# A change to a kernel

A Trainium2 kernel in Tile for eight cores. Each change is traced through the code before it is run; then its result is given, and at the end why.

## The inputs

From the reference program:

~~~python
kernel_name = 'mk_xattn_ffn_d1_seqx_r4_37f202'
~~~

The reference program's inputs, by name, type and shape, before any split over the cores:

~~~text
x: bfloat16 [8, 112, 256]
ctx_1024: bfloat16 [8, 375, 256]
L0_ffn_gate_w: bfloat16 [256, 8]
L0_ffn_w1: bfloat16 [8, 256, 1024]
L0_ffn_b1: bfloat16 [8, 1024]
L0_ffn_w2: bfloat16 [8, 1024, 256]
L0_ffn_b2: bfloat16 [8, 256]
~~~

## The kernel

This version passes the check below.

~~~python
from concourse import mybir
from concourse.replica_groups import CoreAddress, get_dma_mask_from_physical, logical_to_physical_core_id
F32 = mybir.dt.float32
F16 = mybir.dt.float16
BF = mybir.dt.bfloat16
U32 = mybir.dt.uint32
I32 = mybir.dt.int32
ACTF = mybir.ActivationFunctionType
OP = mybir.AluOpType
AX = mybir.AxisListType
T, D, V, E, FF = 112, 256, 375, 8, 1024
NB, JB = 3, 16
VP, VJ = 125, 3
G = E + 1
EPS = 1e-5
NARM = 512
ALL8 = ("core_a", "core_b", "hbm")
def input_shard_spec():
    return {
        "x": (ALL8, None, None),
        "ctx_1024": (ALL8, None, None),
        "L0_ffn_w1": (ALL8, None, None),
        "L0_ffn_b1": (ALL8, None),
        "L0_ffn_w2": (ALL8, None, None),
        "L0_ffn_b2": (ALL8, None),
    }
def peer_masks(chip, node):
    phys = [logical_to_physical_core_id(8 * chip + r, node) for r in range(8)]
    return [get_dma_mask_from_physical(phys[r], phys[0]) for r in range(1, 8)]
def kernel(tc, ins, outs):
    nc = tc.nc
    x_in, ctx_in = ins["x"], ins["ctx_1024"]
    gw_in = ins["L0_ffn_gate_w"]
    w1_in, b1_in, w2_in, b2_in = (ins["L0_ffn_" + n] for n in ("w1", "b1", "w2", "b2"))
    out = outs[0]
    pe, dve, act, pool = nc.tensor, nc.vector, nc.scalar, nc.gpsimd
    with (
        tc.sbuf_pool(name="sb", bufs=1) as sb,
        tc.psum_pool(name="psH", bufs=3) as psH,
        tc.psum_pool(name="psY", bufs=3) as psY,
        tc.psum_pool(name="psC", bufs=1) as psC,
    ):
        recv = sb.tile([128, E, 2, NB, JB], BF, name="recv")
        yr = [sb.tile([128, D], BF, name=f"yr{i}") for i in range(NB)]
        every = sb.tile([T, E, D], BF, name="every")
        shared = [recv[:], *[t[:] for t in yr], every[:]]
        def dummies(n, cols=512):
            d_ps = psY.tile([128, 512], F32, name="d_ps", tag="y")
            for _ in range(n):
                pe.matmul(d_ps[:, :cols], lhsT=zeros[:, :128], rhs=zeros[:, :cols], start=True, stop=True)
        with (
            tc.collective(replica_groups=[list(range(8))], shared_outs=shared, sems=NB + 2) as cc,
            tc.manual_schedule(),
        ):
            ctx = sb.tile([VP, VJ, D], BF, name="ctx")
            nc.sync.dma_start(out=ctx[:], in_=ctx_in[0].rearrange("(p j) d -> p j d", j=VJ))
            x_sb = sb.tile([T, D], BF, name="x_sb")
            nc.scalar.dma_start(out=x_sb[:], in_=x_in[0])
            gw = sb.tile([128, 2, E], BF, name="gw")
            nc.sync.dma_start(out=gw[:], in_=gw_in[:, :].rearrange("(k p) e -> p k e", p=128))
            b1r = sb.tile([8, 128], BF, name="b1r")
            nc.sync.dma_start(out=b1r[:], in_=b1_in[0].rearrange("(c p) -> c p", p=128))
            b2r = sb.tile([1, D], BF, name="b2r")
            nc.sync.dma_start(out=b2r[:], in_=b2_in[:, :])
            w1 = sb.tile([128, 2, FF], BF, name="w1")
            nc.sync.dma_start(out=w1[:], in_=w1_in[0].rearrange("(k p) f -> p k f", p=128))
            w2 = sb.tile([128, 8, D], BF, name="w2")
            nc.sync.dma_start(out=w2[:], in_=w2_in[0].rearrange("(c p) d -> p c d", p=128))
            zeros = sb.tile([128, 512], BF, name="zeros")
            dve.memset(zeros[:], 0.0)
            avg = sb.tile([128, 128], BF, name="avg")
            dve.memset(avg[:], 1.0 / D)
            ident = sb.tile([128, 128], BF, name="ident")
            pool.memset(ident[:], 1.0)
            pool.affine_select(out=ident[:], in_=ident[:], compare_op=OP.is_equal, fill=0.0,
                               base=0, pattern=[[-1, 128]], channel_multiplier=1)
            identh = sb.tile([128, 128], F16, name="identh")
            dve.tensor_copy(out=identh[:], in_=ident[:])
            mhalf = sb.tile([T, 1], F32, name="mhalf")
            dve.memset(mhalf[:], -0.5)
            ones_h = sb.tile([1, 128], F16, name="ones_h")
            dve.memset(ones_h[:], 1.0)
            ones_b = sb.tile([1, 128], BF, name="ones_b")
            dve.memset(ones_b[:], 1.0)
            gch = sb.tile([128, 2, G], F16, name="gch")
            dve.memset(gch[:], 1.0 / D)
            gcl = sb.tile([128, 2, G], F16, name="gcl")
            dve.memset(gcl[:], 0.0)
            utri = sb.tile([T, T], F16, name="utri")
            pool.memset(utri[:], 1.0)
            pool.affine_select(out=utri[:], in_=utri[:], compare_op=OP.is_ge, fill=0.0,
                               base=0, pattern=[[1, T]], channel_multiplier=-1)
            iota_e = sb.tile([T, E], U32, name="iota_e")
            pool.iota(iota_e[:], pattern=[[1, E]], base=0, channel_multiplier=0)
            base_e = sb.tile([1, E], F16, name="base_e")
            pool.iota(base_e[:], pattern=[[128, E]], base=0, channel_multiplier=0,
                      allow_small_or_imprecise_dtypes=True)
            dummies(3)
            st1 = sb.tile([T, 6], F32, name="st1")
            dve.bn_stats(out=st1[:], in_=x_sb[:])
            mv1 = sb.tile([T, 2], F32, name="mv1")
            dve.bn_aggr(out=mv1[:], in_=st1[:])
            xch = sb.tile([T, D], F16, name="xch")
            dve.tensor_scalar(out=xch[:], in0=x_sb[:], scalar1=mv1[:, 0:1], scalar2=None, op0=OP.subtract)
            xcl = sb.tile([T, D], F16, name="xcl")
            dve.scalar_tensor_tensor(out=xcl[:], in0=x_sb[:], scalar=mv1[:, 0:1], in1=xch[:],
                                     op0=OP.subtract, op1=OP.subtract)
            nmx1 = sb.tile([T, 1], F32, name="nmx1")
            rs1 = sb.tile([T, 1], F32, name="rs1")
            pool.tensor_scalar(out=rs1[:], in0=mv1[:, 1:2], scalar1=EPS, scalar2=None, op0=OP.add)
            pool.tensor_tensor(out=rs1[:], in0=rs1[:], in1=mhalf[:], op=OP.pow)
            nrs1 = sb.tile([T, 1], F32, name="nrs1")
            pool.tensor_scalar(out=nrs1[:], in0=rs1[:], scalar1=-1.0, scalar2=None, op0=OP.mult)
            pool.tensor_scalar(out=nmx1[:], in0=mv1[:, 0:1], scalar1=-1.0, scalar2=None, op0=OP.mult)
            iota_s = sb.tile([T, NB, E, JB], F16, name="iota_s")
            pool.iota(iota_s[:], pattern=[[JB, NB], [128, E], [1, JB]], base=1, channel_multiplier=0,
                      allow_small_or_imprecise_dtypes=True)
            ctxT = sb.tile([128, 2, VJ, VP], BF, name="ctxT")
            cps = []
            for k in range(2):
                c_ps = psH.tile([128, VJ, 128], BF, name="c_ps", tag="h")
                for j in range(VJ):
                    pe.transpose(c_ps[:, j, :VP], ctx[:, j, k * 128:(k + 1) * 128], ident[:VP, :VP])
                cps.append(c_ps)
            xh_ps = psC.tile([128, 2, T], F16, name="xh_ps", tag="c0")
            for k in range(2):
                pe.transpose(xh_ps[:, k, :], xch[:, k * 128:(k + 1) * 128], identh[:T, :T])
            xl_ps = psC.tile([128, 2, T], F16, name="xl_ps", tag="c1")
            for k in range(2):
                pe.transpose(xl_ps[:, k, :], xcl[:, k * 128:(k + 1) * 128], identh[:T, :T])
            dve.tensor_copy(out=ctxT[:, 0, :, :], in_=cps[0][:, :, :VP])
            act.copy(out=ctxT[:, 1, :, :], in_=cps[1][:, :, :VP])
            xhT = sb.tile([128, 2, T], F16, name="xhT")
            dve.tensor_copy(out=xhT[:], in_=xh_ps[:])
            xlT = sb.tile([128, 2, T], F16, name="xlT")
            dve.tensor_copy(out=xlT[:], in_=xl_ps[:])
            s_ps = psH.tile([T, VJ, VP], F32, name="s_ps", tag="h")
            for n, (lhs, k) in enumerate(((xhT, 0), (xlT, 0), (xhT, 1), (xlT, 1))):
                pe.matmul(s_ps[:], lhsT=lhs[:, k, :], rhs=ctxT[:, k, :, :], start=(n == 0), stop=(n == 3))
            gm_ps = psY.tile([128, E], F32, name="gm_ps", tag="y")
            for k in range(2):
                pe.matmul(gm_ps[:], lhsT=avg[:], rhs=gw[:, k, :], start=(k == 0), stop=(k == 1))
            gc = sb.tile([128, 2, E], F32, name="gc")
            dve.tensor_tensor(out=gc[:], in0=gw[:], in1=gm_ps[:, None, :].broadcast_to([128, 2, E]), op=OP.subtract)
            dve.tensor_copy(out=gch[:, :, :E], in_=gc[:])
            dve.tensor_tensor(out=gcl[:, :, :E], in0=gc[:], in1=gch[:, :, :E], op=OP.subtract)
            cg_ps = psY.tile([VP, VJ, G], F32, name="cg_ps", tag="y")
            for j in range(VJ):
                for n, (g, k) in enumerate(((gch, 0), (gch, 1), (gcl, 0), (gcl, 1))):
                    pe.matmul(cg_ps[:, j, :], lhsT=ctxT[:, k, j, :], rhs=g[:, k, :], start=(n == 0), stop=(n == 3))
            xg_ps = psY.tile([T, E], F32, name="xg_ps", tag="y")
            terms = [(a, g, k) for a, g in ((xhT, gch), (xhT, gcl), (xlT, gch)) for k in range(2)]
            for n, (a, g, k) in enumerate(terms):
                pe.matmul(xg_ps[:], lhsT=a[:, k, :], rhs=g[:, k, :E], start=(n == 0), stop=(n == 5))
            nmx = sb.tile([T, 1], F32, name="nmx")
            junk = sb.tile([T, VJ, VP], BF, name="junk")
            dve.tensor_scalar(out=junk[:], in0=s_ps[:], scalar1=nrs1[:], scalar2=3.0e38,
                              op0=OP.mult, op1=OP.min, accum_out=nmx[:])
            prob = sb.tile([T, VJ, VP], F16, name="prob")
            ssum = sb.tile([T, 1], F32, name="ssum")
            act.activation(out=prob[:], in_=s_ps[:], func=ACTF.Exp, bias=nmx[:], scale=rs1[:], accum_out=ssum[:])
            cgh = sb.tile([VP, VJ, G], F16, name="cgh")
            dve.tensor_copy(out=cgh[:], in_=cg_ps[:])
            cgl = sb.tile([VP, VJ, G], F16, name="cgl")
            dve.tensor_tensor(out=cgl[:], in0=cg_ps[:], in1=cgh[:], op=OP.subtract)
            xl = sb.tile([T, G], F32, name="xl")
            dve.memset(xl[:, E:G], 0.0)
            dve.tensor_copy(out=xl[:, :E], in_=xg_ps[:])
            pT_ps = psC.tile([VP, VJ, T], F16, name="pT_ps", tag="c0")
            for j in range(VJ):
                pe.transpose(pT_ps[:, j, :], prob[:, j, :], identh[:T, :T])
            rsum = sb.tile([T, 1], F32, name="rsum")
            dve.reciprocal(out=rsum[:], in_=ssum[:])
            dgh = sb.tile([T, T], F16, name="dgh")
            dve.tensor_scalar(out=dgh[:], in0=identh[:T, :T], scalar1=ssum[:], scalar2=None, op0=OP.mult)
            pT = sb.tile([VP, VJ, T], F16, name="pT")
            dve.tensor_copy(out=pT[:], in_=pT_ps[:])
            u_ps = psY.tile([T, D], F32, name="u_ps", tag="y")
            pe.matmul(u_ps[:], lhsT=dgh[:], rhs=x_sb[:], start=True, stop=False)
            for j in range(VJ):
                pe.matmul(u_ps[:], lhsT=pT[:, j, :], rhs=ctx[:, j, :], start=False, stop=(j == VJ - 1))
            lp_ps = psC.tile([T, G], F32, name="lp_ps", tag="c1")
            for n, (g, j) in enumerate([(g, j) for g in (cgh, cgl) for j in range(VJ)]):
                pe.matmul(lp_ps[:], lhsT=pT[:, j, :], rhs=g[:, j, :], start=(n == 0), stop=(n == 5))
            lg = sb.tile([T, G], F32, name="lg")
            dve.scalar_tensor_tensor(out=lg[:], in0=lp_ps[:], scalar=rsum[:], in1=xl[:], op0=OP.mult, op1=OP.add)
            mx8 = sb.tile([T, 8], F32, name="mx8")
            dve.max(out=mx8[:], in_=lg[:, :E])
            d2 = sb.tile([T, 1], F32, name="d2")
            dve.tensor_scalar(out=d2[:], in0=lg[:, E:G], scalar1=lg[:, E:G], scalar2=EPS,
                              op0=OP.mult, op1=OP.subtract)
            m2 = sb.tile([T, 1], F32, name="m2")
            dve.tensor_tensor(out=m2[:], in0=lg[:, E:G], in1=mv1[:, 0:1], op=OP.add)
            ix8 = sb.tile([T, 8], U32, name="ix8")
            dve.max_index(out=ix8[:], in_max=mx8[:], in_values=lg[:, :E])
            oneh = sb.tile([T, E], F16, name="oneh")
            dve.tensor_tensor(out=oneh[:], in0=iota_e[:], in1=ix8[:, 0:1].broadcast_to([T, E]), op=OP.is_equal)
            pos_ps = psC.tile([T, E], F32, name="pos_ps", tag="c1")
            pe.matmul(pos_ps[:], lhsT=ones_h[:, :T], rhs=base_e[:], start=True, stop=False)
            pe.matmul(pos_ps[:], lhsT=utri[:], rhs=oneh[:], start=False, stop=True)
            sq = sb.tile([T, D], F32, name="sq")
            vs2 = sb.tile([T, 1], F32, name="vs2")
            act.activation(out=sq[:], in_=u_ps[:], func=ACTF.Square, bias=nmx1[:], scale=rsum[:], accum_out=vs2[:])
            v2 = sb.tile([T, 1], F32, name="v2")
            dve.tensor_scalar(out=v2[:], in0=vs2[:], scalar1=1.0 / D, scalar2=d2[:], op0=OP.mult, op1=OP.subtract)
            rs2 = sb.tile([T, 1], F32, name="rs2")
            pool.tensor_tensor(out=rs2[:], in0=v2[:], in1=mhalf[:], op=OP.pow)
            xc2 = sb.tile([T, D], F16, name="xc2")
            dve.tensor_scalar(out=xc2[:], in0=u_ps[:], scalar1=rsum[:], scalar2=m2[:], op0=OP.mult, op1=OP.subtract)
            x2 = sb.tile([T, D], F32, name="x2")
            act.activation(out=x2[:], in_=u_ps[:], func=ACTF.Copy, scale=rsum[:])
            junk8 = sb.tile([T, E], F32, name="junk8")
            slot = sb.tile([T, 1], F32, name="slot")
            dve.tensor_tensor_reduce(out=junk8[:], in0=pos_ps[:], in1=oneh[:], scale=1.0, scalar=0.0,
                                     op0=OP.mult, op1=OP.add, accum_out=slot[:])
            P = sb.tile([T, NB, E, JB], F16, name="P")
            dve.tensor_scalar(out=P[:], in0=iota_s[:], scalar1=slot[:], scalar2=rs2[:], op0=OP.is_equal, op1=OP.mult)
            dummies(2)
            msg = sb.tile([128, E, 2, NB, JB], BF, name="msg")
            for k in range(2):
                g_ps = psH.tile([128, NB, E, JB], F32, name="g_ps", tag="h")
                pe.matmul(g_ps[:], lhsT=xc2[:, k * 128:(k + 1) * 128], rhs=P[:], start=True, stop=True)
                dst = msg[:, :, k, :, :].rearrange("p e i j -> p i e j")
                if k == 0:
                    dve.tensor_copy(out=dst, in_=g_ps[:])
                else:
                    act.copy(out=dst, in_=g_ps[:])
            cc.remote_dma_broadcast_einops(recv[:].rearrange("p r k i j -> p r (k i j)"),
                                           msg[:].rearrange("p s k i j -> p s (k i j)"),
                                           remote_sem=cc.sems[0], rearrange="R p S f -> S p R f")
            cc.wait_inc(cc.sems[0], 16, acquire=[recv[:]])
            nb = sb.tile([T, 1], F32, name="nb")
            dve.tensor_scalar(out=nb[:], in0=mx8[:, 0:1], scalar1=rs2[:], scalar2=-1.0, op0=OP.mult, op1=OP.mult)
            wsum = sb.tile([T, 1], F32, name="wsum")
            act.activation(out=junk8[:], in_=lg[:, :E], func=ACTF.Exp, bias=nb[:], scale=rs2[:], accum_out=wsum[:])
            b1T_ps = psC.tile([128, 8], BF, name="b1T_ps", tag="c1")
            pe.transpose(b1T_ps[:], b1r[:], ident[:8, :8])
            b1T = sb.tile([128, 8], F32, name="b1T")
            dve.tensor_copy(out=b1T[:], in_=b1T_ps[:])
            wt = sb.tile([T, 1], F32, name="wt")
            dve.tensor_tensor(out=wsum[:], in0=wsum[:], in1=rs2[:], op=OP.mult)
            dve.reciprocal(out=wt[:], in_=wsum[:])
            warm = sb.tile([T, 1], F32, name="warm")
            act.activation(out=warm[:], in_=rs2[:], func=ACTF.Gelu)
            y_ps = [psY.tile([128, D], F32, name=f"y_ps{i}", tag="y") for i in range(NB)]
            for i in range(NB):
                pe.matmul(y_ps[i][:], lhsT=ones_b[:], rhs=b2r[:], start=True, stop=False)
            PT = sb.tile([128, NB, T], F16, name="PT")
            pt_ps = psC.tile([128, NB, T], F16, name="pt_ps", tag="c0")
            for i in range(NB):
                pe.transpose(pt_ps[:, i, :], P[:, i, :, :], identh[:T, :T])
            dve.tensor_copy(out=PT[:], in_=pt_ps[:])
            hT = [sb.tile([128, NB, 128], BF, name=f"hT{c}") for c in range(8)]
            def up(c):
                h_ps = psH.tile([128, NB, E, JB], F32, name="h_ps", tag="h")
                for k in range(2):
                    pe.matmul(h_ps[:], lhsT=w1[:, k, c * 128:(c + 1) * 128],
                              rhs=recv[:, :, k, :, :].rearrange("p r i j -> p i r j"),
                              start=(k == 0), stop=(k == 1))
                act.activation(out=hT[c][:], in_=h_ps[:].rearrange("p i r j -> p i (r j)"),
                               func=ACTF.Gelu, bias=b1T[:, c:c + 1], scale=1.0)
            def down(c):
                for i in range(NB):
                    pe.matmul(y_ps[i][:], lhsT=hT[c][:, i, :], rhs=w2[:, c, :], start=False, stop=(c == 7))
            for c in range(8):
                up(c)
                if c >= 2:
                    down(c - 2)
            down(6)
            down(7)
            yb = [sb.tile([128, D], BF, name=f"yb{i}") for i in range(NB)]
            for i in range(NB):
                if i == 1:
                    act.copy(out=yb[i][:], in_=y_ps[i][:])
                else:
                    dve.tensor_copy(out=yb[i][:], in_=y_ps[i][:])
                cc.remote_dma_broadcast_einops(yr[i][:], yb[i][:], remote_sem=cc.sems[1 + i],
                                               rearrange="R (S a) f -> S (R a) f")
                cc.wait_inc(cc.sems[1 + i], 16, acquire=[yr[i][:]])
            o_ps = psC.tile([T, D], F32, name="o_ps", tag="c1")
            for i in range(NB):
                pe.matmul(o_ps[:], lhsT=PT[:, i, :], rhs=yr[i][:], start=(i == 0), stop=(i == NB - 1))
            res = sb.tile([T, D], BF, name="res")
            dve.scalar_tensor_tensor(out=res[:], in0=o_ps[:], scalar=wt[:], in1=x2[:], op0=OP.mult, op1=OP.add)
            total = sum(bin(m).count("1") for m in peer_masks(0, 0))
            for arm in tc.SwitchCoreId([mybir.EngineType.Pool, mybir.EngineType.SP], n=NARM):
                rank = arm.logical % 8
                if rank == 0:
                    cc.wait_inc(cc.sems[NB + 1], total, acquire=[every[:]])
                    nc.sync.dma_start(out=out[0], in_=res[:])
                    nc.sync.dma_start(out=out[1:, :, :].rearrange("r p f -> p r f"), in_=every[:, 1:, :])
                else:
                    phys = logical_to_physical_core_id(arm.logical - rank, arm.node_id_4)
                    to = CoreAddress.from_physical(phys)
                    cc.remote_dma(every[:, rank, :], res[:], remote_sem=cc.sems[NB + 1], pid=to.pnc,
                                  routing_id=to.rid, dma_engine_mask=get_dma_mask_from_physical(arm.pa.phys, phys))
~~~

## The check

Each version is built for the chip and then run in the instruction-level simulator with its race detector on. The run must end, and the outputs must be finite and agree with the reference within bounds. A version can fail by a data race, a semaphore race, a deadlock, NaN or inf, wrong values, a read of memory that it has not written, or a refusal by the build. The simulator fills memory that was never written with NaN and refuses most reads of bytes that still belong to an earlier tile. Tile gives a tile its slot at its first write; tiles of one tag take their slots in the order in which the code first writes them, while other ready work may be reordered; a deadlock over slots is found when the kernel is built. The race detector takes semaphore waits and drains, with what follows from them, as order. Queue order serves between TensorE's matmuls and transposes, except in the row-tile case below; on another engine it does not order a compute instruction's write after an earlier compute instruction's read, whatever the distance. It also counts as data races, when nothing orders them, two engines on one PSUM bank and 32-partition quadrant, reads included; two matmuls from different row tiles of one tiling mode into one bank and quadrant; and two Pool instructions in which different Q7 cores both read or both write the same 16 partitions, the cores being counted from each operand's start partition. A wait on an engine's compute instruction covers its earlier compute instructions. Most reads of SBUF or PSUM bytes last written under another tensor's name are refused, padding included.

## Change 1, to the kernel above

~~~diff
--- before.py
+++ after.py
@@ -10,6 +10,9 @@
 AX = mybir.AxisListType
 T, D, V, E, FF = 112, 256, 375, 8, 1024
 NB, JB = 3, 16
+CAP = NB * JB
+NB2 = 4
+MW = 2 * NB * JB + 2
 VP, VJ = 125, 3
 G = E + 1
 EPS = 1e-5
@@ -40,16 +43,20 @@
         tc.psum_pool(name="psY", bufs=3) as psY,
         tc.psum_pool(name="psC", bufs=1) as psC,
     ):
-        recv = sb.tile([128, E, 2, NB, JB], BF, name="recv")
+        recv = sb.tile([128, E, MW], BF, name="recv")
+        recv_t = recv[:, :, :2 * CAP].rearrange("p r (k i j) -> p r k i j", k=2, i=NB)
+        recv2 = sb.tile([128, E, 2, NB2, JB], BF, name="recv2")
+        yr2 = sb.tile([128, NB2, D], BF, name="yrb")
+        every2 = sb.tile([T, E, D], BF, name="every2")
         yr = [sb.tile([128, D], BF, name=f"yr{i}") for i in range(NB)]
         every = sb.tile([T, E, D], BF, name="every")
-        shared = [recv[:], *[t[:] for t in yr], every[:]]
+        shared = [recv[:], *[t[:] for t in yr], every[:], recv2[:], yr2[:], every2[:]]
         def dummies(n, cols=512):
             d_ps = psY.tile([128, 512], F32, name="d_ps", tag="y")
             for _ in range(n):
                 pe.matmul(d_ps[:, :cols], lhsT=zeros[:, :128], rhs=zeros[:, :cols], start=True, stop=True)
         with (
-            tc.collective(replica_groups=[list(range(8))], shared_outs=shared, sems=NB + 2) as cc,
+            tc.collective(replica_groups=[list(range(8))], shared_outs=shared, sems=NB + 5) as cc,
             tc.manual_schedule(),
         ):
             ctx = sb.tile([VP, VJ, D], BF, name="ctx")
@@ -80,6 +87,8 @@
             dve.memset(mhalf[:], -0.5)
             ones_h = sb.tile([1, 128], F16, name="ones_h")
             dve.memset(ones_h[:], 1.0)
+            ones_t = sb.tile([T, 128], F16, name="ones_t")
+            dve.memset(ones_t[:], 1.0)
             ones_b = sb.tile([1, 128], BF, name="ones_b")
             dve.memset(ones_b[:], 1.0)
             gch = sb.tile([128, 2, G], F16, name="gch")
@@ -198,6 +207,8 @@
             pos_ps = psC.tile([T, E], F32, name="pos_ps", tag="c1")
             pe.matmul(pos_ps[:], lhsT=ones_h[:, :T], rhs=base_e[:], start=True, stop=False)
             pe.matmul(pos_ps[:], lhsT=utri[:], rhs=oneh[:], start=False, stop=True)
+            cnt_ps = psC.tile([128, E], F32, name="cnt_ps", tag="c0")
+            pe.matmul(cnt_ps[:], lhsT=ones_t[:], rhs=oneh[:], start=True, stop=True)
             sq = sb.tile([T, D], F32, name="sq")
             vs2 = sb.tile([T, 1], F32, name="vs2")
             act.activation(out=sq[:], in_=u_ps[:], func=ACTF.Square, bias=nmx1[:], scale=rsum[:], accum_out=vs2[:])
@@ -214,20 +225,22 @@
             dve.tensor_tensor_reduce(out=junk8[:], in0=pos_ps[:], in1=oneh[:], scale=1.0, scalar=0.0,
                                      op0=OP.mult, op1=OP.add, accum_out=slot[:])
             P = sb.tile([T, NB, E, JB], F16, name="P")
+            msg = sb.tile([128, E, MW], BF, name="msg")
+            msg_t = msg[:, :, :2 * CAP].rearrange("p r (k i j) -> p r k i j", k=2, i=NB)
+            cnt8 = sb.tile([128, E], F32, name="cnt8")
+            dve.max(out=cnt8[:], in_=cnt_ps[:])
+            dve.tensor_copy(out=msg[:, :, 2 * CAP:], in_=cnt8[:, None, 0:1].broadcast_to([128, E, 2]))
             dve.tensor_scalar(out=P[:], in0=iota_s[:], scalar1=slot[:], scalar2=rs2[:], op0=OP.is_equal, op1=OP.mult)
             dummies(2)
-            msg = sb.tile([128, E, 2, NB, JB], BF, name="msg")
             for k in range(2):
                 g_ps = psH.tile([128, NB, E, JB], F32, name="g_ps", tag="h")
                 pe.matmul(g_ps[:], lhsT=xc2[:, k * 128:(k + 1) * 128], rhs=P[:], start=True, stop=True)
-                dst = msg[:, :, k, :, :].rearrange("p e i j -> p i e j")
+                dst = msg_t[:, :, k, :, :].rearrange("p e i j -> p i e j")
                 if k == 0:
                     dve.tensor_copy(out=dst, in_=g_ps[:])
                 else:
                     act.copy(out=dst, in_=g_ps[:])
-            cc.remote_dma_broadcast_einops(recv[:].rearrange("p r k i j -> p r (k i j)"),
-                                           msg[:].rearrange("p s k i j -> p s (k i j)"),
-                                           remote_sem=cc.sems[0], rearrange="R p S f -> S p R f")
+            cc.remote_dma_broadcast_einops(recv[:], msg[:], remote_sem=cc.sems[0], rearrange="R p S f -> S p R f")
             cc.wait_inc(cc.sems[0], 16, acquire=[recv[:]])
             nb = sb.tile([T, 1], F32, name="nb")
             dve.tensor_scalar(out=nb[:], in0=mx8[:, 0:1], scalar1=rs2[:], scalar2=-1.0, op0=OP.mult, op1=OP.mult)
@@ -250,12 +263,17 @@
             for i in range(NB):
                 pe.transpose(pt_ps[:, i, :], P[:, i, :, :], identh[:T, :T])
             dve.tensor_copy(out=PT[:], in_=pt_ps[:])
+            most = sb.tile([1, E], F32, name="most")
+            dve.tensor_copy(out=most[:], in_=recv[0:1, :, 2 * CAP])
+            dve.max(out=most[:], in_=most[:])
+            most_i = sb.tile([1, 1], I32, name="most_i")
+            dve.tensor_copy(out=most_i[:], in_=most[:, 0:1])
             hT = [sb.tile([128, NB, 128], BF, name=f"hT{c}") for c in range(8)]
             def up(c):
                 h_ps = psH.tile([128, NB, E, JB], F32, name="h_ps", tag="h")
                 for k in range(2):
                     pe.matmul(h_ps[:], lhsT=w1[:, k, c * 128:(c + 1) * 128],
-                              rhs=recv[:, :, k, :, :].rearrange("p r i j -> p i r j"),
+                              rhs=recv_t[:, :, k, :, :].rearrange("p r i j -> p i r j"),
                               start=(k == 0), stop=(k == 1))
                 act.activation(out=hT[c][:], in_=h_ps[:].rearrange("p i r j -> p i (r j)"),
                                func=ACTF.Gelu, bias=b1T[:, c:c + 1], scale=1.0)
@@ -294,3 +312,59 @@
                     to = CoreAddress.from_physical(phys)
                     cc.remote_dma(every[:, rank, :], res[:], remote_sem=cc.sems[NB + 1], pid=to.pnc,
                                   routing_id=to.rid, dma_engine_mask=get_dma_mask_from_physical(arm.pa.phys, phys))
+            over = nc.values_load(most_i[0:1, 0:1])
+            with tc.If(over > CAP):
+                base = sb.tile([T, D], F32, name="base")
+                dve.scalar_tensor_tensor(out=base[:], in0=o_ps[:], scalar=wt[:], in1=x2[:], op0=OP.mult, op1=OP.add)
+                iota2 = sb.tile([T, NB2, E, JB], F16, name="iota2")
+                pool.iota(iota2[:], pattern=[[JB, NB2], [128, E], [1, JB]], base=CAP + 1, channel_multiplier=0,
+                          allow_small_or_imprecise_dtypes=True)
+                P2 = sb.tile([T, NB2, E, JB], F16, name="P2")
+                dve.tensor_scalar(out=P2[:], in0=iota2[:], scalar1=slot[:], scalar2=rs2[:],
+                                  op0=OP.is_equal, op1=OP.mult)
+                msg2 = sb.tile([128, E, 2, NB2, JB], BF, name="msg2")
+                for k in range(2):
+                    g_ps = psH.tile([128, NB2, E, JB], F32, name="g2_ps", tag="h")
+                    pe.matmul(g_ps[:], lhsT=xc2[:, k * 128:(k + 1) * 128], rhs=P2[:], start=True, stop=True)
+                    dve.tensor_copy(out=msg2[:, :, k, :, :].rearrange("p e i j -> p i e j"), in_=g_ps[:])
+                cc.remote_dma_broadcast_einops(recv2[:].rearrange("p r k i j -> p r (k i j)"),
+                                               msg2[:].rearrange("p s k i j -> p s (k i j)"),
+                                               remote_sem=cc.sems[NB + 2], rearrange="R p S f -> S p R f")
+                cc.wait_inc(cc.sems[NB + 2], 16, acquire=[recv2[:]])
+                PT2 = sb.tile([128, NB2, T], F16, name="PT2")
+                pt_ps = psC.tile([128, NB2, T], F16, name="pt2_ps", tag="c0")
+                for i in range(NB2):
+                    pe.transpose(pt_ps[:, i, :], P2[:, i, :, :], identh[:T, :T])
+                dve.tensor_copy(out=PT2[:], in_=pt_ps[:])
+                y2_ps = [psY.tile([128, 2, D], F32, name=f"y2_ps{i}", tag="y") for i in range(2)]
+                hT2 = [sb.tile([128, NB2, 128], BF, name=f"hTb{c}") for c in range(8)]
+                for c in range(8):
+                    h_ps = psH.tile([128, NB2, E, JB], F32, name="h2_ps", tag="h")
+                    for k in range(2):
+                        pe.matmul(h_ps[:], lhsT=w1[:, k, c * 128:(c + 1) * 128],
+                                  rhs=recv2[:, :, k, :, :].rearrange("p r i j -> p i r j"),
+                                  start=(k == 0), stop=(k == 1))
+                    act.activation(out=hT2[c][:], in_=h_ps[:].rearrange("p i r j -> p i (r j)"),
+                                   func=ACTF.Gelu, bias=b1T[:, c:c + 1], scale=1.0)
+                for i in range(NB2):
+                    pe.matmul(y2_ps[i // 2][:, i % 2, :], lhsT=ones_b[:], rhs=b2r[:], start=True, stop=False)
+                    for c in range(8):
+                        pe.matmul(y2_ps[i // 2][:, i % 2, :], lhsT=hT2[c][:, i, :], rhs=w2[:, c, :],
+                                  start=False, stop=(c == 7))
+                yb2 = sb.tile([128, NB2, D], BF, name="yb2")
+                for i in range(2):
+                    dve.tensor_copy(out=yb2[:, 2 * i:2 * i + 2, :], in_=y2_ps[i][:])
+                cc.remote_dma_broadcast_einops(yr2[:].rearrange("p i d -> p (i d)"),
+                                               yb2[:].rearrange("p i d -> p (i d)"), remote_sem=cc.sems[NB + 3],
+                                               rearrange="R (S a) f -> S (R a) f")
+                cc.wait_inc(cc.sems[NB + 3], 16, acquire=[yr2[:]])
+                o2_ps = psY.tile([T, D], F32, name="o2_ps", tag="y")
+                for i in range(NB2):
+                    pe.matmul(o2_ps[:], lhsT=PT2[:, i, :], rhs=yr2[:, i, :], start=(i == 0), stop=(i == NB2 - 1))
+                res2 = sb.tile([T, D], BF, name="res2")
+                dve.scalar_tensor_tensor(out=res2[:], in0=o2_ps[:], scalar=wt[:], in1=base[:],
+                                         op0=OP.mult, op1=OP.add)
+                cc.remote_dma_broadcast_einops(every2[:], res2[:], remote_sem=cc.sems[NB + 4],
+                                               repeat="R p f -> S p R f")
+                cc.wait_inc(cc.sems[NB + 4], 16, acquire=[every2[:]])
+                nc.sync.dma_start(out=out[:, :, :].rearrange("r p f -> p r f"), in_=every2[:])
~~~

### Trace

1. Hunks in order.
 - Constants CAP = 48, NB2 = 4, MW = 2·48 + 2 = 98.
 - `recv` becomes [128, 8, 98] BF with the view `recv_t`. `recv2`, `yr2` and `every2` join `shared`, and sems go from 5 to 8.
 - `ones_t` [112, 128] F16 is filled by a DVE memset.
 - `cnt_ps` [128, 8] F32 is added on psC tag "c0", with one matmul.
 - `msg` becomes [128, 8, 98] and is made earlier. `cnt8` is added, and a count goes into columns 96 and 97.
 - The first broadcast sends whole rows of 98.
 - `most` and `most_i` are read from `recv`, and `up` reads `recv_t`.
 - A register load and `tc.If(over > CAP)` hold a second pass over slots 49 to 112, using sems 5, 6, 7 and tags "h", "c0", "y".

2. Views. `recv[:, :, :2 * CAP].rearrange("p r (k i j) -> p r k i j", k=2, i=NB)` splits 96 = 2·3·16, so j = 16. For fixed k the offset is r·98 + k·48 + i·16 + j. The last element is r=7, k=1, i=2, j=15: 686 + 48 + 32 + 15 = 781, below 8·98 = 784. The matmul's moving operand keeps three free dims (3, 8, 16), 384 columns, within 512. Rows start at multiples of 196 bytes, so BF alignment holds. `msg_t` has the same arithmetic. This closes.

3. Is every byte of `msg` written before it is sent? Columns 0–47 come from the DVE copy (k=0), 48–95 from the ACT copy (k=1), and 96–97 from `dve.tensor_copy(out=msg[:, :, 2 * CAP:], in_=cnt8[:, None, 0:1].broadcast_to([128, E, 2]))`, over all 128 partitions. 96 + 2 = 98, so nothing is left unwritten. The broadcast takes `msg[:]` under its own name. Its pattern "R p S f -> S p R f" is unchanged, and only f moves from 96 to 98.

4. The count. `pe.matmul(cnt_ps[:], lhsT=ones_t[:], rhs=oneh[:], ...)` contracts 112 partitions. Both operands are F16 starting at partition 0, and the output is 128 × 8 in F32 PSUM. Each row is the token count per expert. `dve.max` over 8 values gives 8 sorted values, and column 0 is the largest. It has one PSUM input and an SBUF output, which is legal for VectorE. Counts reach at most 112, exact in BF.

5. Slots of "c0", bufs=1: the written order is `xh_ps`, `pT_ps`, `cnt_ps`, `pt_ps`, then `pt2_ps`. `pT_ps` is last read by the `pT` copy, and `pT` feeds `u_ps` and `lp_ps` before `oneh` can exist, so that DVE read precedes the count matmul by data. Could DVE hold `cnt_ps` while PE needs it? `dve.max(cnt8)` needs only that matmul, already issued on PE. The `pt_ps` transposes come much later and wait for this read. Nothing on PE ahead of `cnt_ps` depends on `cnt8`. There is no cycle. The c0 bank differs from the c1 bank that holds `pos_ps`, so a DVE read of `cnt_ps` beside other PE work meets no shared bank.

6. PE does `dummies(2)` and the `g_ps` matmuls with `P` after the count. DVE runs max, copy, then `P`. `slot` needs `pos_ps`, issued before. This only adds delay.

7. `most`: `dve.tensor_copy(out=most[:], in_=recv[0:1, :, 2 * CAP])` reads [1, 8] with step 98, after `cc.wait_inc(cc.sems[0], 16, acquire=[recv[:]])`. Row r holds rank r's maximum, so after the second `dve.max` every core has the same global maximum. That max reads and writes `most` in place: eight inputs, eight outputs. Could an output overwrite an unread input? The eight results are known only after the last input, so no early overwrite follows. `most_i` converts a small exact integer to I32. DVE reads `recv` and PE reads `recv`; reads do not conflict, and SBUF has no bank rule.

8. Consecutive DVE instructions, such as `cnt8` then its copy or `most` then its max, are read-after-write on one engine. The Trainium skill warns that the pipeline flush does not make these safe without a semaphore. Under Tile these dependencies are tracked by access, and there is no `tile_critical` around them.

9. Is the branch taken? Slots are 128·e + position, with position counted from 1. The earlier `iota_s` covers positions 1 to 48 only, and a token past 48 would get an all-zero row in `P` and lose its FFN term. The passing kernel agrees with the reference, so on these inputs the maximum is very likely at most 48 and `over > CAP` is false. All cores hold the same value, so a split in which one core waits for a peer that skipped cannot arise.

10. The block must still build. Semaphore indices: NB+2 = 5, NB+3 = 6, NB+4 = 7, with 8 allocated; `sems[NB + 1]` = 4 is untouched. PSUM: `g2_ps` and `h2_ps` are 4·8·16·4 = 2048 bytes, one bank, N = 512. `y2_ps` is 2·256·4 = 2048 bytes. `pt2_ps` is 4·112·2 = 896 bytes. Banks stay 3 + 3 + 2 = 8. Tag "y" takes `y2_ps0`, `y2_ps1`, `o2_ps` in order of first write, three slots, with the `y_ps` tiles already copied to `yb`.

11. Two groups in one `y2_ps` bank: i=0 runs its bias and eight c matmuls to stop before i=1 starts. The second start clears bits, not data, and group 0 is already finished. Columns are disjoint, so the sums stand.

12. Values if it were taken: `iota2` spans 49 to 48 + 896 + 15 + 49 = 1008, exact in F16, covering positions 49–112. `base` reads `o_ps`, the last c1 tile, not overwritten. `every2[:]` gets all eight ranks and goes to `out` after rank 0's earlier writes. That DRAM overwrite is on the tracked tensor `out`. `repeat="R p f -> S p R f"` is an argument with no printed definition, so its acceptance cannot be shown here.

13. Control flow: `over = nc.values_load(most_i[0:1, 0:1])` reads a written SBUF word after `most_i`'s copy. It follows `SwitchCoreId` on Pool and SP. On rank 0, Pool or SP may be held by `cc.wait_inc(cc.sems[NB + 1], total, ...)`, which needs only the peers' `remote_dma`, issued before their own If. No cycle across cores. A skipped If performs no increments and no waits on sems 5–7, so no stray count remains.

14. Space: additions are about 4 KiB each for `every2` and P2-class tiles, 8 KiB for `hT2`, and 2 KiB each for `recv2`, `yr2`, `msg2`; the total stays far below 208 KiB.

15. Weighing: no fault is met on the always-run path. The riskiest new access there is the DVE read of `recv` columns 96–97, closed by the copy into `msg[:, :, 2 * CAP:]` and the wait that acquires `recv`. Residual risk lies in how the builder takes remote transfers and waits inside `tc.If`, and in the `repeat` form; either would show as a refusal or a build-time deadlock. The forecast is a pass with the branch skipped.

Verdict before the run: it passes the check (chance of passing: 70 in 100).

### Result

The version passed the check.

## Why change 1 passed

A near version deadlocked:

~~~text
concourse.bass_interp.DeadlockException: Deadlock detected!
Tile yr2_108 (needed by I-115, InstRemoteDMABroadcastHostgenTriggerAnt from kernel.py::59) is waiting for a slot of tag 'yr2' (without tag= or offset=, a tile's tag is its name) of pool 'sb' (bufs=1); all of that tag's slots are held by yr2_112.
If the tiles on a line above must be live at the same time, raise bufs= for their tag or give some of them another tag.
Core 0, ins I-316, InstRemoteDMABroadcastHostgenTriggerAnt from kernel.py::243 deadlocked waiting for instruction I-115, InstRemoteDMABroadcastHostgenTriggerAnt from kernel.py::59 to complete in instruction I-316
[cut]
~~~

From that version to this one:

~~~diff
--- before.py
+++ after.py
@@ -47,5 +47,5 @@
         recv_t = recv[:, :, :2 * CAP].rearrange("p r (k i j) -> p r k i j", k=2, i=NB)
         recv2 = sb.tile([128, E, 2, NB2, JB], BF, name="recv2")
-        yr2 = sb.tile([128, NB2, D], BF, name="yr2")
+        yr2 = sb.tile([128, NB2, D], BF, name="yrb")
         every2 = sb.tile([T, E, D], BF, name="every2")
         yr = [sb.tile([128, D], BF, name=f"yr{i}") for i in range(NB)]
~~~

The riskiest lines are the names of the new `sb` tiles. The message states the deciding rule: without `tag=` or `offset=`, a tile's tag is its name. Pool `sb` has `bufs=1`, so two tiles of one name share one slot.

The list `yr` uses `name=f"yr{i}"` for i = 0, 1, 2, so it already makes a `yr2`. The near version also named the new [128, NB2, D] buffer `yr2`. Both are in `shared`, which `tc.collective` takes. Its message has I-115, from kernel.py::59, needing `yr2_108` while `yr2_112` holds the only slot. By creation order, 108 is likely the new buffer and 112 likely `yr[2]`, four tiles later. I-316 waits on I-115, and nothing frees the slot. That deadlock is found at build, so no program reached a chip.

Here `name="yrb"` gives the buffer its own tag and slot. The likely reason that one slot could not serve both is that the collective needs all its shared outputs from its start.

One collision remains: `yb = [... name=f"yb{i}" ...]` makes `yb2`, and the branch makes another `yb2`. These are plain send sources used one after the other: the first is read by its broadcast before the branch writes the second, so the shared slot can be freed. The `hTb{c}` names avoid `hT{c}`.

The trace in hindsight. The forecast was right. No step decided the near version's fault: step 10 checked PSUM tags, and none compared the names of `sb` tiles.

Step 13 is false in "Pool or SP may be held by `cc.wait_inc(...)`": by default that call executes nothing, and later accesses to `every` wait. Also false there is that a skipped If "performs no increments": the join pads the path that announces less.

Step 14 is false in "about 4 KiB each for `every2` and P2-class tiles": `P2` is 4·8·16·2 = 1024 bytes.

Step 15 is false in "the DVE read of `recv` columns 96–97": `recv[0:1, :, 2 * CAP]` reads column 96 alone.

Step 9 inferred the untaken branch, and step 12 left `repeat=` open. The pass settles that the build accepts `repeat=` and transfers inside `tc.If`. It does not show which way the branch went.

To carry over. When a change adds tiles to a `bufs=1` pool without `tag=`, expand every f-string name in that pool and compare it with the new names, above all for buffers listed together as a collective's shared outputs.
